# Causal attention times SiLU of a quantized gated FFN, plus residual

A Trainium2 kernel in raw Bass, and a series of changes to it. Each change is traced through the code, then its result is given.

The kernel handles `B` = 4 batches, with the first and last written out and the middle ones in a `Fori` loop on every engine. The Tensor engine does the projections and feed-forward products in hi/lo `F32R` splits, and the row-maximum scores, transposed scores and value products, walking `NG` = 4 head groups of `SLOTS` = 10 slots. The Scalar engine does Exp, Tanh and PSUM copies, the Vector engine does layer norm, maxima, subtractions and gating, GpSimd masks and splits, and the Sync and Scalar queues move data through DRAM scratch. All matrix results share the eight banks of `ps`, and bank `MI` holds in turn hidden tiles, the transposed maxima of groups 1 to 3 and the `project_down` sums. Only counting semaphores order the engines, most waits naming a running count over batches, groups or slots.

## The inputs

The reference program's inputs, by name, type and shape:

~~~text
L0_attn_x: float32 [4, 512, 256]
L0_attn_Wq: float32 [256, 256]
L0_attn_Wk: float32 [256, 256]
L0_attn_Wv: float32 [256, 256]
L0_attn_Wo: float32 [256, 256]
L0_ffn_wq_gate: int32 [704, 256]
L0_ffn_s_gate: float32 [704]
L0_ffn_wq_up: int32 [704, 256]
L0_ffn_s_up: float32 [704]
L0_ffn_wq_down: int32 [256, 704]
L0_ffn_s_down: float32 [256]
~~~

## The kernel

This version passes the check below.

~~~python
from contextlib import ExitStack
import concourse.bass as bass
from concourse import mybir
ALU = mybir.AluOpType
ACT = mybir.ActivationFunctionType
F32 = mybir.dt.float32
F32R = mybir.dt.float32r
BF16 = mybir.dt.bfloat16
I32 = mybir.dt.int32
P = 128
B, T, D = 4, 512, 256
NH, HD = 16, 16
HID = 704
KD = D // P
TT = T // P
HT = -(-HID // P)
HIDP = HT * P
GH = 4
NG = NH // GH
HH = NH // 2
UNITS = GH * TT
SLOTS = 10
RC = T // HD
ROWC = 3 * HD
EPS = 1e-5
ZERO_POINT = 128.0
SCALE = float(HD) ** -0.5
NEG = -1e38
LOWEST = -3e38
MAGIC = float(0x5F3759DF)
NEWTON = 4
LN_STEPS = 2 * TT + 3 + 3 * NEWTON
SM0, SM1, ST0, ST1, BZ, GA, GB, MI = range(8)
MAX_RING = ((SM0, SM1, ST0, ST1), (SM0, SM1, GA))
ST_RING = (GB, ST0, ST1)
QK_BANKS = (GA, SM0, GA, SM1)
TILE_SLOTS = {m: [divmod(4 * (m - 1) + q, SLOTS) for q in range(4)] for m in range(1, HT)}
def max_bank(g, k):
    ring = MAX_RING[g // 2]
    return ring[(SLOTS * g + k) % 4] if g < 2 else ring[k % 3]
def slot_blocks(k):
    if k < GH:
        return [(k, 0, 0)]
    if k < 2 * GH:
        return [(k - GH, 1, 0), (k - GH, 3, 3 * P)]
    return [(2 * (k - 2 * GH), 2, 0), (2 * (k - 2 * GH) + 1, 2, 2 * P)]
SLOT_OF = {(a, j): (k, c) for k in range(SLOTS) for a, j, c in slot_blocks(k)}
def max_blocks(k):
    return [(a, TT - 1 - j, c) for a, j, c in slot_blocks(k)]
def build(nc, x, wqkvT, woT, wgT, wuT, wdT, sg, su, sd, out):
    with ExitStack() as ctx:
        def sb(name, shape, dt=F32):
            return ctx.enter_context(nc.sbuf_tensor(name, shape, dt))
        def sem(name):
            return ctx.enter_context(nc.semaphore(name))
        ps = ctx.enter_context(nc.psum_tensor("ps", [P, 8, 512], F32))
        qp = sb("qp", [P, NH, T], F32R)
        kp = sb("kp", [P, NH, T], F32R)
        pt = sb("pt", [P, SLOTS, T])
        vt = sb("vt", [P, TT, NH, HD + 1])
        xin = sb("xin", [P, TT, D])
        xh = sb("xh", [P, KD, T], F32R)
        xl = sb("xl", [P, KD, T], F32R)
        wh = sb("wh", [P, KD, 3 * D], F32R)
        wl = sb("wl", [P, KD, 3 * D], F32R)
        woh = sb("woh", [P, KD, D], F32R)
        wol = sb("wol", [P, KD, D], F32R)
        guh = sb("guh", [P, 2, KD, HIDP], F32R)
        gul = sb("gul", [P, 2, KD, HIDP], F32R)
        wdh = sb("wdh", [P, HT, D], F32R)
        wdl = sb("wdl", [P, HT, D], F32R)
        hh = sb("hh", [P, HT, T], F32R)
        hl = sb("hl", [P, HT, T], F32R)
        xn = sb("xn", [P, TT, D])
        zbuf = sb("zbuf", [P, 3, T])
        zs = zbuf[:, 0, :]
        zc = zbuf[:, 1, :]
        lc = zbuf[:, 2, :]
        rl = sb("rl", [P, RC])
        zh = sb("zh", [P, 2, T], F32R)
        zl = sb("zl", [P, 2, T], F32R)
        act = sb("act", [P, 2, T])
        u = sb("u", [P, TT, D])
        fth = sb("fth", [P, D])
        tri = sb("tri", [P, T], BF16)
        ident = sb("ident", [P, P])
        sdb = sb("sdb", [P, D])
        cn = sb("cn", [P, P])
        ctr = sb("ctr", [32, P], F32R)
        mx = sb("mx", [P, UNITS])
        stats = sb("stats", [P, TT, 6])
        mv = sb("mv", [P, TT, 2])
        nw = sb("nw", [P, 4, TT])
        nwi = sb("nwi", [P, 2, TT], I32)
        sgt = sb("sgt", [P, 3, HT])
        hsg = sb("hsg", [P, HT])
        qk_dram = nc.dram_tensor("qk_scratch", [2, 2, HH, 2, HD, T], F32, kind="Internal").ap()
        z_dram = nc.dram_tensor("z_scratch", [NG, P, T], F32, kind="Internal").ap()
        rl_dram = nc.dram_tensor("rl_scratch", [2, HH, T], F32, kind="Internal").ap()
        zero_dram = nc.dram_tensor("zero_scratch", [2, HH, T], F32, kind="Internal").ap()
        x_loaded = sem("x_loaded")
        wqkv_loaded, wo_loaded, gu_loaded, wd_loaded = map(
            sem, ("wqkv_loaded", "wo_loaded", "gu_loaded", "wd_loaded"))
        sc_loaded, sd_loaded, zero_stored = map(sem, ("sc_loaded", "sd_loaded", "zero_stored"))
        qk_stored = [sem(f"qk_stored_{c}") for c in range(4)]
        pack_loaded = [sem("pack_loaded_a"), sem("pack_loaded_b")]
        c_loaded = sem("c_loaded")
        z_stored = sem("z_stored")
        l_loaded = [sem("l_loaded_a"), sem("l_loaded_b")]
        rl_stored = sem("rl_stored")
        z_loaded = [sem("z_loaded_a"), sem("z_loaded_b")]
        res_loaded, out_stored = sem("res_loaded"), sem("out_stored")
        consts, pool_step, gu_float, wd_float = map(sem, ("consts", "pool_step", "gu_float", "wd_float"))
        qp_zero, kp_zero, kp_ones, dve_const = map(sem, ("qp_zero", "kp_zero", "kp_ones", "dve_const"))
        hi_done, lo_done, sc_step = map(sem, ("hi_done", "lo_done", "sc_step"))
        ln_step, xn_done, xt_ready, xhi_done, xlo_done = map(
            sem, ("ln_step", "xn_done", "xt_ready", "xhi_done", "xlo_done"))
        qk_ready, qhi_done, qlo_done, v_ready, v_done = map(
            sem, ("qk_ready", "qhi_done", "qlo_done", "v_ready", "v_done"))
        gu_ready, tanh_done, gate_done, h_done, hhi_done, hlo_done = map(
            sem, ("gu_ready", "tanh_done", "gate_done", "h_done", "hhi_done", "hlo_done"))
        f_ready, f_done, fth_done, u_done = map(sem, ("f_ready", "f_done", "fth_done", "u_done"))
        sm_ready, max_done, cn_done, ct_ready, ct_copied = map(
            sem, ("sm_ready", "max_done", "cn_done", "ct_ready", "ct_copied"))
        st_ready, exp_done, mask_done, pv_done, z_copied = map(
            sem, ("st_ready", "exp_done", "mask_done", "pv_done", "z_copied"))
        rl_done, zn_done, zhi_done, o_ready, o_used, out_done = map(
            sem, ("rl_done", "zn_done", "zhi_done", "o_ready", "o_used", "out_done"))
        zlo_done = [sem("zlo_done_a"), sem("zlo_done_b")]
        stage = [act[:], xn[:].rearrange("p i d -> p (i d)").rearrange("p (s n) -> p s n", s=2)] * 2
        flat = pt[:].rearrange("p s n -> p (s n)")
        n_qkv, n_o, n_gu = KD * 3 * D, KD * D, 2 * KD * HIDP
        raw_qkv = flat[:, 0:n_qkv]
        raw_o = flat[:, n_qkv:n_qkv + n_o]
        raw_gu = flat[:, n_qkv + n_o:n_qkv + n_o + n_gu]
        raw_d = zbuf[:].rearrange("p a n -> p (a n)")
        def first(b):
            return isinstance(b, int) and b == 0
        def last(b):
            return isinstance(b, int) and b == B - 1
        def carry(engine, register):
            engine.reg_alu(register, register, 1, ALU.bitwise_or)
        block = ctx.enter_context(nc.Block())
        @block.sync
        def _(sp):
            sp.dma_start(xin[:], x[0].rearrange("(i p) d -> p i d", p=P)).then_inc(x_loaded, 16)
            sp.dma_start(raw_qkv.rearrange("p (k n) -> p k n", k=KD),
                         wqkvT.rearrange("(k p) n -> p k n", p=P)).then_inc(wqkv_loaded, 16)
            g4 = raw_gu.bitcast(I32).rearrange("p (w k n) -> p w k n", w=2, k=KD)
            sp.dma_start(g4[:, 0], wgT.rearrange("(k p) n -> p k n", p=P)).then_inc(gu_loaded, 16)
            sp.dma_start(g4[:, 1], wuT.rearrange("(k p) n -> p k n", p=P)).then_inc(gu_loaded, 16)
            sp.dma_start(raw_o.rearrange("p (k n) -> p k n", k=KD),
                         woT.rearrange("(k p) n -> p k n", p=P)).then_inc(wo_loaded, 16)
            sp.dma_start(sgt[:, 0, :], sg).then_inc(sc_loaded, 16)
            sp.dma_start(sgt[:, 1, :], su).then_inc(sc_loaded, 16)
            sp.dma_start(sdb[:], sd.rearrange("(a d) -> a d", a=1).to_broadcast([P, D])).then_inc(sd_loaded, 16)
            sp.wait_ge(qp_zero, 1)
            sp.dma_start(zero_dram, qp[64:66, 0:HH, :].bitcast(F32)).then_inc(zero_stored, 16)
            sp.wait_ge(kp_zero, 1)
            sp.wait_ge(dve_const, 1)
            sp.dma_start(kp[ROWC:ROWC + 2, :, :].bitcast(F32), u[0:HD, :, :]).then_inc(kp_ones, 16)
            sp.dma_start(raw_d.bitcast(I32).rearrange("p (m n) -> p m n", m=HT),
                         wdT.rearrange("(m p) n -> p m n", p=P)).then_inc(wd_loaded, 16)
            sp.wait_ge(zero_stored, 16)
            sp.wait_ge(kp_ones, 16)
            def store_z(b, g):
                sp.wait_ge(z_copied, NG * b + g + 1)
                sp.dma_start(z_dram[g], zs).then_inc(z_stored, 16)
                sp.wait_ge(z_stored, 16 * (NG * b + g + 1))
            def load_z(b, g):
                half, part = g // 2, 64 * (g % 2)
                if g == 0 and not first(b):
                    sp.wait_ge(zlo_done[1], b)
                if g == 2:
                    sp.wait_ge(zlo_done[0], b + 1)
                rows = z_dram[g].rearrange("(a r) n -> a r n", a=GH)
                sp.dma_start(zbuf[part:part + 64, 1, :], rows[:, 0:HD, :]).then_inc(z_loaded[half], 16)
            def load_sums(b, half):
                if half == 1:
                    sp.wait_ge(rl_stored, 16 * (2 * b + 1))
                elif not first(b):
                    sp.wait_ge(rl_stored, 32 * b)
                sums = z_dram[2 * half:2 * half + 2].rearrange("g (a r) (d c) -> (g a) r d c", a=GH, c=RC)
                sp.dma_start(rl[:], sums[:, HD, :, :]).then_inc(l_loaded[half], 16)
            def rl_trip(b, half):
                sp.wait_ge(rl_done, 2 * b + half + 1)
                sp.dma_start(rl_dram[half], rl[:]).then_inc(rl_stored, 16)
                sp.wait_ge(rl_stored, 16 * (2 * b + half + 1))
                sp.dma_start(lc, rl_dram[half].rearrange("h (o n) -> h o n", o=1).to_broadcast([HH, HD, T])
                             ).then_inc(z_loaded[half], 16)
            def c_rows(b, g):
                sp.wait_ge(ct_copied, NG * b + g + 1)
                sp.dma_start(qp[ROWC:ROWC + 2, GH * g:GH * (g + 1), :].bitcast(F32),
                             ctr[:].bitcast(F32)).then_inc(c_loaded, 16)
            def store_out(b, p):
                sp.wait_ge(out_done, 2 * b + p + 1)
                sp.dma_start(out[b].rearrange("(i p) d -> p i d", p=P)[:, 2 * p:2 * p + 2, :],
                             xin[:, 2 * p:2 * p + 2, :]).then_inc(out_stored, 16)
            def stack(b, half):
                heads = slice(HH * half, HH * (half + 1))
                if not first(b):
                    sp.wait_ge(st_ready, NG * SLOTS * b - (0 if half else 2 * SLOTS))
                for c in (2 * half, 2 * half + 1):
                    sp.wait_ge(qk_stored[c], 32 * (b + 1))
                for w, buf, both, again in ((0, qp, 0, 2 * HD), (1, kp, HD, 0)):
                    sp.dma_start(buf[both:both + 2 * HD, heads, :].bitcast(F32),
                                 qk_dram[w, half].rearrange("h s d n -> (s d) h n")).then_inc(pack_loaded[half], 16)
                    sp.dma_start(buf[again:again + HD, heads, :].bitcast(F32),
                                 qk_dram[w, half, :, 0].rearrange("h d n -> d h n")).then_inc(pack_loaded[half], 16)
                sp.dma_start(qp[ROWC:ROWC + 2, heads, :].bitcast(F32), zero_dram).then_inc(pack_loaded[half], 16)
            def batch(b):
                if not first(b):
                    store_z(b - 1, 3)
                    load_sums(b - 1, 1)
                stack(b, 1)
                if not first(b):
                    load_z(b - 1, 2)
                    load_z(b - 1, 3)
                    rl_trip(b - 1, 1)
                c_rows(b, 0)
                if first(b):
                    sp.wait_ge(xn_done, TT)
                else:
                    store_out(b - 1, 0)
                    store_out(b - 1, 1)
                    sp.wait_ge(out_stored, 32 * b)
                sp.dma_start(xin[:], x[B - 1 if last(b) else b + 1].rearrange("(i p) d -> p i d", p=P)
                             ).then_inc(x_loaded, 16)
                c_rows(b, 1)
                c_rows(b, 2)
                store_z(b, 0)
                load_z(b, 0)
                c_rows(b, 3)
                store_z(b, 1)
                load_z(b, 1)
                load_sums(b, 0)
                if not last(b):
                    sp.wait_ge(xn_done, TT * (b + 2))
                    sp.dma_start(xin[:], x[b].rearrange("(i p) d -> p i d", p=P)).then_inc(res_loaded, 16)
                rl_trip(b, 0)
                store_z(b, 2)
                if not last(b):
                    stack(b + 1, 0)
            stack(0, 0)
            batch(0)
            with sp.Fori(1, B - 1) as b:
                batch(b)
            batch(B - 1)
            store_z(B - 1, 3)
            load_sums(B - 1, 1)
            load_z(B - 1, 2)
            load_z(B - 1, 3)
            rl_trip(B - 1, 1)
            store_out(B - 1, 0)
            store_out(B - 1, 1)
            sp.wait_ge(out_stored, 32 * B)
        @block.tensor
        def _(pe):
            def split3(dst, lh, ll, rh, rl, start, stop):
                nc.tensor.matmul(dst, lh, rh, start=start, stop=False)
                nc.tensor.matmul(dst, lh, rl, start=False, stop=False)
                return nc.tensor.matmul(dst, ll, rh, start=False, stop=stop)
            def transpose_x(b):
                pe.wait_ge(xn_done, TT * (b + 1))
                if not first(b):
                    pe.wait_ge(max_done, NG * SLOTS * b)
                for k in range(KD):
                    for i in range(TT):
                        last = nc.tensor.transpose(ps[:, SM0 + k, i * P:(i + 1) * P],
                                                   xn[:, i, k * P:(k + 1) * P], ident[:])
                    last.then_inc(xt_ready, 1)
            def project_qk(b, c):
                if c == 0:
                    pe.wait_ge(xlo_done, KD * (b + 1))
                    if first(b):
                        pe.wait_ge(hi_done, 1)
                        pe.wait_ge(lo_done, 1)
                if c == 2:
                    pe.wait_ge(qlo_done, 4 * b + 1)
                col = (c % 2) * D + (c // 2) * P
                for k in range(KD):
                    mm = split3(ps[:, QK_BANKS[c], :], wh[:, k, col:col + P], wl[:, k, col:col + P],
                                xh[:, k, :], xl[:, k, :], k == 0, k == KD - 1)
                mm.then_inc(qk_ready, 1)
            def project_v(b):
                for n in range(2):
                    for i in (2 * n, 2 * n + 1):
                        for k in range(KD):
                            rows = slice(i * P, (i + 1) * P)
                            dst = ps[:, ST0 + n, (i % 2) * D:(i % 2 + 1) * D]
                            last = split3(dst, xh[:, k, rows], xl[:, k, rows], wh[:, k, 2 * D:], wl[:, k, 2 * D:],
                                          k == 0, k == KD - 1)
                    last.then_inc(v_ready, 1)
            def gate_up(b, m, between=None):
                banks = (GA, GB) if m % 2 == 0 else (MI, BZ)
                if m == 0 and first(b):
                    pe.wait_ge(hi_done, 4)
                    pe.wait_ge(lo_done, 4)
                if m == 0:
                    pe.wait_ge(qlo_done, 4 * b + 3)
                if m == 1 and not first(b):
                    pe.wait_ge(f_done, TT * b)
                if m >= 2:
                    pe.wait_ge(h_done, HT * b + m - 1)
                cols = slice(m * P, (m + 1) * P)
                for w in range(2):
                    if w == 1 and m == 0 and not first(b):
                        pe.wait_ge(exp_done, NG * SLOTS * b)
                    if w == 1 and m == 1 and not first(b):
                        pe.wait_ge(z_copied, NG * b)
                    if w == 1 and m == HT - 1:
                        pe.wait_ge(ct_copied, NG * b + 1)
                    for k in range(KD):
                        last = split3(ps[:, banks[w], :], guh[:, w, k, cols], gul[:, w, k, cols],
                                      xh[:, k, :], xl[:, k, :], k == 0, k == KD - 1)
                        if between and (w, k) != (1, 1):
                            between(2 * w + k)
                last.then_inc(gu_ready, 1)
                if between:
                    between(3)
            def maxima_slot(b, g, k):
                if k == 0 and g % 2 == 0:
                    pe.wait_ge(pack_loaded[g // 2], 16 * 5 * (b + 1))
                if k == 0 and first(b) and g == 0:
                    pe.wait_ge(kp_ones, 16)
                n = SLOTS * g + k
                if g == 0 and k == 1:
                    pe.wait_ge(qlo_done, 4 * b + 4)
                if g == 0 and k == 2:
                    pe.wait_ge(v_done, 2 * b + 2)
                if g == 1 and k in (6, 7) and not first(b):
                    pe.wait_ge(o_used, 2 * (b - 1) + k - 5)
                if g == 2 and k == 2:
                    pe.wait_ge(h_done, HT * b + 5)
                depth = len(MAX_RING[g // 2])
                if g < 2 and n >= depth:
                    pe.wait_ge(max_done, NG * SLOTS * b + n - depth + 1)
                if g >= 2 and (g, k) != (2, 2):
                    before = {0: (g - 1, 6 if g == 2 else 9), 1: (g - 1, 7 if g == 2 else 7), 2: (g - 1, 8)}
                    pg, pk = before[k] if k < depth else (g, k - depth)
                    pe.wait_ge(max_done, NG * SLOTS * b + SLOTS * pg + pk + 1)
                for a, i, c in max_blocks(k):
                    h, w = GH * g + a, (i + 1) * P
                    last = nc.tensor.matmul(ps[:, max_bank(g, k), c:c + w], qp[:, h, i * P:(i + 1) * P],
                                            kp[:, h, 0:w], start=True, stop=True)
                last.then_inc(sm_ready, 1)
            def transpose_c(b, g):
                pe.wait_ge(cn_done, 2 * (NG * b + g + 1))
                if g < 2:
                    pe.wait_ge(h_done, HT * b + (4 if g == 0 else HT))
                else:
                    pe.wait_ge(f_done, TT * b + g - 1)
                dst = ps[:, BZ, 0:P] if g == 0 else ps[:, MI, 0:P]
                nc.tensor.transpose(dst, cn[:], ident[:]).then_inc(ct_ready, 1)
            def project_out(b, over_maxima=True):
                for half in range(2):
                    pe.wait_ge(zlo_done[half], b + 1)
                if over_maxima:
                    pe.wait_ge(max_done, NG * SLOTS * (b + 1) + 14)
                for n in range(2):
                    for i in (2 * n, 2 * n + 1):
                        rows = slice(i * P, (i + 1) * P)
                        for k in range(2):
                            dst = ps[:, SM0 + n, (i % 2) * D:(i % 2 + 1) * D]
                            last = split3(dst, zh[:, k, rows], zl[:, k, rows], woh[:, k, :], wol[:, k, :],
                                          k == 0, k == 1)
                    last.then_inc(o_ready, 1)
            def scores_slot(b, g, k):
                if k == 0:
                    pe.wait_ge(c_loaded, 16 * (NG * b + g + 1))
                n = SLOTS * g + k
                if n == 0:
                    pe.wait_ge(h_done, HT * b + 5)
                elif n < 3:
                    pe.wait_ge(max_done, NG * SLOTS * b + 2 * SLOTS - 2 + n)
                else:
                    pe.wait_ge(exp_done, NG * SLOTS * b + n - 2)
                blocks = slot_blocks(k)
                for a, j, c in blocks:
                    h = GH * g + a
                    last = nc.tensor.matmul(ps[:, ST_RING[n % 3], c:c + T - j * P], kp[:, h, j * P:(j + 1) * P],
                                            qp[:, h, j * P:], start=True, stop=True)
                last.then_inc(st_ready, 1)
            def values(b, g, js, stage):
                if js[0] == 0 and g == 0:
                    pe.wait_ge(h_done, HT * (b + 1))
                elif js[0] == 0:
                    pe.wait_ge(z_copied, NG * b + g)
                pe.wait_ge(mask_done, SLOTS * (NG * b + g) + (4, 8, 10)[stage])
                for j in js:
                    for a in range(GH):
                        k, c = SLOT_OF[a, j]
                        last = nc.tensor.matmul(ps[32 * a:32 * a + HD + 1, BZ, j * P:],
                                                vt[:, j, GH * g + a, :], pt[:, k, c:c + T - j * P],
                                                start=(j == 0), stop=(j == 2))
                last.then_inc(pv_done, 1)
            def project_down(b, i, ms):
                if ms[0] == 0 and i == 0:
                    pe.wait_ge(hlo_done, HT * (b + 1))
                    if first(b):
                        pe.wait_ge(hi_done, 5)
                        pe.wait_ge(lo_done, 5)
                elif ms[0] == 0:
                    pe.wait_ge(f_done, TT * b + i)
                if ms[0] == 0 and i + 1 < NG:
                    pe.wait_ge(ct_copied, NG * b + i + 2)
                rows = slice(i * P, (i + 1) * P)
                for m in ms:
                    mm = split3(ps[:, MI, 0:D], hh[:, m, rows], hl[:, m, rows], wdh[:, m, :], wdl[:, m, :],
                                m == 0, m == HT - 1)
                if ms[-1] == HT - 1:
                    mm.then_inc(f_ready, 1)
            def batch(b):
                def last_values(q):
                    if q == 0:
                        values(b - 1, 3, (1, 3), 1)
                    if q == 1:
                        values(b - 1, 3, (2,), 2)
                gate_up(b, 0, None if first(b) else last_values)
                project_v(b)
                for m in range(1, HT):
                    gate_up(b, m, lambda q: maxima_slot(b, *TILE_SLOTS[m][q]))
                    if m == HT - 2:
                        if not first(b):
                            project_out(b - 1)
                        transpose_c(b, 0)
                for g in range(NG):
                    for k in range(SLOTS):
                        scores_slot(b, g, k)
                        if g + 2 < NG:
                            maxima_slot(b, g + 2, k)
                        if g and k == 1:
                            values(b, g - 1, (1, 3), 1)
                        if k == 2 and g + 1 < NG:
                            transpose_c(b, g + 1)
                        if k >= 4:
                            project_down(b, g, (k - 4,))
                        if g and k == 4:
                            values(b, g - 1, (2,), 2)
                        if not last(b) and g == 3 and k in (2, 4, 6, 8):
                            project_qk(b + 1, k // 2 - 1)
                    values(b, g, (0,), 0)
                    if g == 2 and not last(b):
                        transpose_x(b + 1)
            pe.wait_ge(consts, 2)
            transpose_x(0)
            for c in range(4):
                project_qk(0, c)
            batch(0)
            with pe.Fori(1, B - 1) as b:
                batch(b)
            batch(B - 1)
            values(B - 1, 3, (1, 3), 1)
            values(B - 1, 3, (2,), 2)
            project_out(B - 1, over_maxima=False)
        @block.scalar
        def _(act_e):
            act_e.wait_ge(wqkv_loaded, 16)
            nc.scalar.copy(wh[:].rearrange("p k n -> p (k n)"), raw_qkv).then_inc(hi_done, 1)
            act_e.wait_ge(wo_loaded, 16)
            nc.scalar.copy(woh[:].rearrange("p k n -> p (k n)"), raw_o).then_inc(hi_done, 1)
            def split_gu_hi():
                for w in range(2):
                    act_e.wait_ge(gu_float, w + 1)
                    nc.scalar.copy(guh[:, w].rearrange("p k n -> p (k n)"),
                                   raw_gu[:, w * KD * HIDP:(w + 1) * KD * HIDP]).then_inc(hi_done, 1)
            def split_x(b):
                for k in range(KD):
                    act_e.wait_ge(xt_ready, KD * b + k + 1)
                    if k == 0 and not first(b):
                        act_e.wait_ge(v_ready, 2 * b)
                        act_e.wait_ge(gu_ready, HT * b)
                    nc.scalar.copy(xh[:, k, :], ps[:, SM0 + k, :]).then_inc(xhi_done, 1)
            def chunk_hi(b, c):
                act_e.wait_ge(qk_ready, 4 * b + c + 1)
                if c < 2 and not first(b):
                    act_e.wait_ge(pack_loaded[0], 80 * b)
                    act_e.wait_ge(pack_loaded[1], 80 * b)
                if c == 0 and not first(b):
                    act_e.wait_ge(hlo_done, HT * b)
                if c == 1:
                    act_e.wait_ge(xt_ready, KD * (b + 1))
                if c >= 2:
                    act_e.wait_ge(qk_stored[c - 2], 32 * (b + 1))
                nc.scalar.copy(stage[c][:, 0, :].bitcast(F32R), ps[:, QK_BANKS[c], :]).then_inc(qhi_done, 1)
            def store_qk(b, c):
                act_e.wait_ge(qlo_done, 4 * b + c + 1)
                for s in range(2):
                    act_e.dma_start(qk_dram[c % 2, c // 2, :, s], stage[c][:, s, :]).then_inc(qk_stored[c], 16)
            def copy_c(b, g):
                n = NG * b + g + 1
                act_e.wait_ge(ct_ready, n)
                if g or not first(b):
                    act_e.wait_ge(c_loaded, 16 * (n - 1))
                src = ps[0:32, BZ, 0:P] if g == 0 else ps[0:32, MI, 0:P]
                nc.scalar.copy(ctr[:], src).then_inc(ct_copied, 1)
            def copy_z(b, g):
                act_e.wait_ge(pv_done, 3 * (NG * b + g + 1))
                if g or not first(b):
                    act_e.wait_ge(z_stored, 16 * (NG * b + g))
                nc.scalar.copy(zs, ps[:, BZ, :]).then_inc(z_copied, 1)
            def ffn_tanh(b, i):
                act_e.wait_ge(f_done, TT * b + i + 1)
                if i or not first(b):
                    act_e.wait_ge(u_done, TT * b + i)
                nc.scalar.activation(fth[:], u[:, i, :], ACT.Tanh, scale=0.5).then_inc(fth_done, 1)
            def batch(b):
                if not first(b):
                    ffn_tanh(b - 1, TT - 1)
                    copy_z(b - 1, NG - 1)
                for m in range(HT):
                    if m == 1:
                        for n in range(2):
                            act_e.wait_ge(v_ready, 2 * b + n + 1)
                            nc.scalar.copy(vt[:, 2 * n:2 * n + 2, :, 0:HD],
                                           ps[:, ST0 + n, :].rearrange("p (i h d) -> p i h d", i=2, d=HD)
                                           ).then_inc(v_done, 1)
                    if m == HT - 1:
                        copy_c(b, 0)
                    act_e.wait_ge(gu_ready, HT * b + m + 1)
                    if m >= 2:
                        act_e.wait_ge(hlo_done, HT * b + m - 1)
                    if m == 0:
                        act_e.wait_ge(qk_stored[2], 32 * (b + 1))
                    if m == 0 and first(b):
                        act_e.wait_ge(sc_step, 1)
                    gbank = GA if m % 2 == 0 else MI
                    nc.scalar.activation(act[:, m % 2, :], ps[:, gbank, :], ACT.Tanh,
                                         scale=hsg[:, m:m + 1]).then_inc(tanh_done, 1)
                if first(b):
                    act_e.wait_ge(wd_float, 1)
                    nc.scalar.copy(wdh[:].rearrange("p m n -> p (m n)"), raw_d).then_inc(hi_done, 1)
                    act_e.wait_ge(lo_done, 5)
                for g in range(NG):
                    for k in range(SLOTS):
                        act_e.wait_ge(st_ready, SLOTS * (NG * b + g) + k + 1)
                        if k in (0, 4, 8) and not (first(b) and g == 0):
                            act_e.wait_ge(pv_done, 3 * (NG * b + g) - 2 + k // 4)
                        nc.scalar.activation(pt[:, k, :], ps[:, ST_RING[(SLOTS * g + k) % 3], :], ACT.Exp,
                                             scale=SCALE).then_inc(exp_done, 1)
                        if k == 1 and g:
                            ffn_tanh(b, g - 1)
                        if k == 2 and g + 1 < NG:
                            copy_c(b, g + 1)
                        if k == 6 and g:
                            copy_z(b, g - 1)
                        if g == 3 and not last(b):
                            if k == 0:
                                split_x(b + 1)
                            if k in (3, 5, 7, 9):
                                chunk_hi(b + 1, (k - 3) // 2)
                            if k in (5, 7, 9):
                                store_qk(b + 1, (k - 5) // 2)
                if not last(b):
                    store_qk(b + 1, 3)
            split_x(0)
            for c in range(4):
                if c == 2:
                    split_gu_hi()
                chunk_hi(0, c)
                if c:
                    store_qk(0, c - 1)
            store_qk(0, 3)
            batch(0)
            with act_e.Fori(1, B - 1) as b:
                batch(b)
            batch(B - 1)
            ffn_tanh(B - 1, TT - 1)
            copy_z(B - 1, NG - 1)
        @block.gpsimd
        def _(pool):
            spare = pool.alloc_register("pool_spare")
            pool.reg_mov(spare, 1)
            nc.gpsimd.memset(ident[:], 0.0).then_inc(pool_step, 1)
            nc.gpsimd.memset(tri[:], 0.0).then_inc(pool_step, 1)
            pool.wait_ge(pool_step, 2)
            nc.gpsimd.affine_select(out=ident[:], in_=ident[:], compare_op=ALU.not_equal, fill=1.0, base=0,
                                    pattern=[[-1, P]], channel_multiplier=1).then_inc(consts, 1)
            nc.gpsimd.affine_select(out=tri[:, T - P:], in_=tri[:, T - P:], compare_op=ALU.is_ge, fill=NEG,
                                    base=0, pattern=[[-1, P]], channel_multiplier=1).then_inc(consts, 1)
            pool.wait_ge(consts, 2)
            nc.gpsimd.memset(qp[:].bitcast(F32), 0.0).then_inc(qp_zero, 1)
            nc.gpsimd.memset(kp[:].bitcast(F32), 0.0).then_inc(kp_zero, 1)
            for w in range(2):
                pool.wait_ge(gu_loaded, 32)
                part = raw_gu[:, w * KD * HIDP:(w + 1) * KD * HIDP]
                nc.gpsimd.tensor_scalar(part, part.bitcast(I32), -ZERO_POINT, 1.0, ALU.add, ALU.mult).then_inc(gu_float, 1)
            pool.wait_ge(qp_zero, 1)
            pool.wait_ge(kp_zero, 1)
            pool.wait_ge(gu_float, 2)
            def split_z(b, half):
                n = 2 * b + half
                pool.wait_ge(zn_done, n + 1)
                if half == 0 and not first(b):
                    pool.wait_ge(o_ready, 2 * b)
                carry(pool, spare)
                nc.gpsimd.tensor_scalar(zh[:, half, :], zc, 1.0, 1.0, ALU.mult, ALU.mult).then_inc(zhi_done, 1)
                pool.wait_ge(zhi_done, n + 1)
                nc.gpsimd.tensor_tensor(zl[:, half, :], zc, zh[:, half, :].bitcast(F32),
                                        ALU.subtract).then_inc(zlo_done[half], 1)
            def batch(b):
                for m in range(HT):
                    if m in (0, 4) and not first(b):
                        split_z(b - 1, m // 4)
                    pool.wait_ge(h_done, HT * b + m + 1)
                    if m == 0 and not first(b):
                        pool.wait_ge(f_ready, TT * b)
                    carry(pool, spare)
                    nc.gpsimd.tensor_scalar(hh[:, m, :], act[:, m % 2, :], 1.0, 1.0, ALU.mult, ALU.mult).then_inc(hhi_done, 1)
                    pool.wait_ge(hhi_done, HT * b + m + 1)
                    nc.gpsimd.tensor_tensor(hl[:, m, :], act[:, m % 2, :], hh[:, m, :].bitcast(F32),
                                            ALU.subtract).then_inc(hlo_done, 1)
                if first(b):
                    pool.wait_ge(wd_loaded, 16)
                    nc.gpsimd.tensor_scalar(raw_d, raw_d.bitcast(I32), -ZERO_POINT, 1.0, ALU.add, ALU.mult).then_inc(wd_float, 1)
                for g in range(NG):
                    for k in range(SLOTS):
                        pool.wait_ge(exp_done, SLOTS * (NG * b + g) + k + 1)
                        blocks = pt[:, k, :].rearrange("p (a c) -> p a c", c=P)
                        step = (4, 3, 2)[k // GH]
                        diag = blocks[:, 0:4:step, :] if k >= GH else blocks[:, 0:1, :]
                        carry(pool, spare)
                        nc.gpsimd.affine_select(out=diag, in_=diag, compare_op=ALU.is_ge, fill=0.0, base=0,
                                                pattern=[[0, diag.shape[1]], [1, P]],
                                                channel_multiplier=-1).then_inc(mask_done, 1)
            batch(0)
            with pool.Fori(1, B - 1) as b:
                batch(b)
            batch(B - 1)
            split_z(B - 1, 0)
            split_z(B - 1, 1)
            pool.wait_ge(consts, spare)
        @block.vector
        def _(dve):
            spare = dve.alloc_register("dve_spare")
            dve.reg_mov(spare, 1)
            nc.vector.memset(u[0:HD, :, :], 1.0).then_inc(dve_const, 1)
            nc.vector.memset(vt[:, :, :, HD:HD + 1], 1.0).then_inc(dve_const, 1)
            nc.vector.memset(cn[:], 0.0).then_inc(dve_const, 1)
            def newton(b):
                s = [LN_STEPS * b]
                def step(ins, wait=True):
                    s[0] = s[0] + 1
                    ins.then_inc(ln_step, 1)
                    if wait:
                        dve.wait_ge(ln_step, s[0])
                dve.wait_ge(x_loaded, 16 * (b + 1))
                if not first(b):
                    dve.wait_ge(qk_stored[3], 32 * b)
                for i in range(TT):
                    step(nc.vector.bn_stats(stats[:, i, :], xin[:, i, :]), i == TT - 1)
                carry(dve, spare)
                for i in range(TT):
                    step(nc.vector.bn_aggr(mv[:, i, :], stats[:, i, :]), i == TT - 1)
                v, y, t = nw[:, 0, :], nw[:, 1, :], nw[:, 2, :]
                step(nc.vector.tensor_scalar(v, mv[:, :, 1], EPS, None, ALU.add))
                step(nc.vector.tensor_scalar(nwi[:, 0, :], v.bitcast(I32), 1, None, ALU.logical_shift_right))
                step(nc.vector.tensor_scalar(y.bitcast(I32), nwi[:, 0, :], -1.0, MAGIC, ALU.mult, ALU.add))
                for _ in range(NEWTON):
                    step(nc.vector.tensor_tensor(t, y, y, ALU.mult))
                    step(nc.vector.scalar_tensor_tensor(t, t, -0.5, v, ALU.mult, ALU.mult))
                    step(nc.vector.scalar_tensor_tensor(y, t, 1.5, y, ALU.add, ALU.mult))
                for i in range(TT):
                    nc.vector.tensor_scalar(xn[:, i, :], xin[:, i, :], mv[:, i, 0:1], nw[:, 1, i:i + 1],
                                            ALU.subtract, ALU.mult).then_inc(xn_done, 1)
            def split_gu_lo():
                for w in range(2):
                    dve.wait_ge(hi_done, 3 + w)
                    nc.vector.tensor_tensor(gul[:, w].rearrange("p k n -> p (k n)"),
                                            raw_gu[:, w * KD * HIDP:(w + 1) * KD * HIDP],
                                            guh[:, w].rearrange("p k n -> p (k n)").bitcast(F32),
                                            ALU.subtract).then_inc(lo_done, 1)
            def invert_sums(b, half):
                if half or not first(b):
                    dve.wait_ge(zn_done, 2 * b + half)
                dve.wait_ge(l_loaded[half], 16 * (b + 1))
                nc.vector.reciprocal(rl[:], rl[:]).then_inc(rl_done, 1)
            def norm_z(b, half):
                dve.wait_ge(z_loaded[half], 48 * (b + 1))
                nc.vector.tensor_tensor(zc, zc, lc, ALU.mult).then_inc(zn_done, 1)
            def hidden(b, m):
                gbank, ubank = (GA, GB) if m % 2 == 0 else (MI, BZ)
                a = act[:, m % 2, :]
                n = HT * b + m + 1
                dve.wait_ge(tanh_done, n)
                nc.vector.scalar_tensor_tensor(a, a, 1.0, ps[:, gbank, :], ALU.add, ALU.mult).then_inc(gate_done, 1)
                dve.wait_ge(gate_done, n)
                nc.vector.scalar_tensor_tensor(a, ps[:, ubank, :], sgt[:, 2, m:m + 1], a,
                                               ALU.mult, ALU.mult).then_inc(h_done, 1)
            def maxima(b, g, k):
                dve.wait_ge(sm_ready, SLOTS * (NG * b + g) + k + 1)
                if k == 0 and (g or not first(b)):
                    dve.wait_ge(cn_done, 2 * (NG * b + g))
                carry(dve, spare)
                for a, i, c in max_blocks(k):
                    w = (i + 1) * P
                    s = ps[:, max_bank(g, k), c:c + w]
                    n = TT * a + i
                    last = nc.vector.tensor_tensor_reduce(s, s, tri[:, T - w:], 1.0, LOWEST, ALU.add, ALU.max,
                                                          mx[:, n:n + 1])
                last.then_inc(max_done, 1)
            def negate(b, g):
                n = NG * b + g + 1
                dve.wait_ge(max_done, SLOTS * n)
                if g or not first(b):
                    dve.wait_ge(ct_ready, n - 1)
                nc.vector.tensor_scalar(cn[:, 0:UNITS].bitcast(F32R), mx[:], -1.0, None, ALU.mult).then_inc(cn_done, 1)
                dve.wait_ge(cn_done, 2 * n - 1)
                nc.vector.scalar_tensor_tensor(cn[:, UNITS:2 * UNITS], mx[:], -1.0, cn[:, 0:UNITS],
                                               ALU.mult, ALU.subtract).then_inc(cn_done, 1)
            def finish(b):
                for n in range(2):
                    k = 2 * b + n + 1
                    dve.wait_ge(o_ready, k)
                    un = u[:, 2 * n:2 * n + 2, :]
                    nc.vector.scalar_tensor_tensor(un, ps[:, SM0 + n, :].rearrange("p (i d) -> p i d", i=2), 0.5, un,
                                                   ALU.mult, ALU.mult).then_inc(o_used, 1)
                    dve.wait_ge(o_used, k)
                    yield_wait(b, n)
                    nc.vector.tensor_tensor(xin[:, 2 * n:2 * n + 2, :], xin[:, 2 * n:2 * n + 2, :], un,
                                            ALU.add).then_inc(out_done, 1)
            def yield_wait(b, n):
                if n == 0:
                    if isinstance(b, int) and b == B - 1:
                        dve.wait_ge(x_loaded, 16 * (B + 1))
                    else:
                        dve.wait_ge(res_loaded, 16 * (b + 1))
            def scale_f(b, i):
                dve.wait_ge(f_ready, TT * b + i + 1)
                if i == 0:
                    if first(b):
                        dve.wait_ge(sd_loaded, 16)
                        dve.wait_ge(kp_ones, 16)
                    else:
                        dve.wait_ge(out_done, 2 * b)
                nc.vector.tensor_tensor(u[:, i, :], ps[:, MI, 0:D], sdb[:], ALU.mult).then_inc(f_done, 1)
            def gate_f(b, i):
                dve.wait_ge(fth_done, TT * b + i + 1)
                nc.vector.scalar_tensor_tensor(u[:, i, :], fth[:], 1.0, u[:, i, :],
                                               ALU.add, ALU.mult).then_inc(u_done, 1)
            def split_x(b):
                for k in range(KD):
                    dve.wait_ge(xhi_done, KD * b + k + 1)
                    nc.vector.tensor_tensor(xl[:, k, :], ps[:, SM0 + k, :], xh[:, k, :].bitcast(F32),
                                            ALU.subtract).then_inc(xlo_done, 1)
            def chunk_lo(b, c):
                dve.wait_ge(qhi_done, 4 * b + c + 1)
                nc.vector.tensor_tensor(stage[c][:, 1, :].bitcast(F32R), ps[:, QK_BANKS[c], :], stage[c][:, 0, :],
                                        ALU.subtract).then_inc(qlo_done, 1)
            def batch(b):
                if not first(b):
                    scale_f(b - 1, TT - 1)
                    gate_f(b - 1, TT - 1)
                    norm_z(b - 1, 0)
                hidden(b, 0)
                for m in range(1, HT):
                    for g, k in TILE_SLOTS[m]:
                        maxima(b, g, k)
                        if (g, k) == (0, SLOTS - 1):
                            negate(b, 0)
                    hidden(b, m)
                    if not first(b):
                        if m == 1:
                            invert_sums(b - 1, 1)
                        if m == 3:
                            norm_z(b - 1, 1)
                        if m == 4:
                            finish(b - 1)
                negate(b, 1)
                if first(b):
                    dve.wait_ge(hi_done, 5)
                    nc.vector.tensor_tensor(wdl[:].rearrange("p m n -> p (m n)"), raw_d,
                                            wdh[:].rearrange("p m n -> p (m n)").bitcast(F32),
                                            ALU.subtract).then_inc(lo_done, 1)
                for g in range(NG):
                    for k in range(SLOTS):
                        if g + 2 < NG:
                            maxima(b, g + 2, k)
                        if g and k == 0:
                            scale_f(b, g - 1)
                        if g and k == 3:
                            gate_f(b, g - 1)
                    if g + 2 < NG:
                        negate(b, g + 2)
                    if g == 2 and not last(b):
                        newton(b + 1)
                if not last(b):
                    split_x(b + 1)
                    chunk_lo(b + 1, 0)
                    chunk_lo(b + 1, 1)
                    chunk_lo(b + 1, 2)
                invert_sums(b, 0)
                if not last(b):
                    chunk_lo(b + 1, 3)
            dve.wait_ge(hi_done, 1)
            nc.vector.tensor_tensor(wl[:].rearrange("p k n -> p (k n)"), raw_qkv,
                                    wh[:].rearrange("p k n -> p (k n)").bitcast(F32),
                                    ALU.subtract).then_inc(lo_done, 1)
            dve.wait_ge(hi_done, 2)
            nc.vector.tensor_tensor(wol[:].rearrange("p k n -> p (k n)"), raw_o,
                                    woh[:].rearrange("p k n -> p (k n)").bitcast(F32),
                                    ALU.subtract).then_inc(lo_done, 1)
            newton(0)
            split_x(0)
            for c in range(4):
                if c == 2:
                    split_gu_lo()
                chunk_lo(0, c)
            dve.wait_ge(sc_loaded, 32)
            nc.vector.tensor_scalar(hsg[:], sgt[:, 0, :], 0.5, None, ALU.mult).then_inc(sc_step, 1)
            dve.wait_ge(sc_step, 1)
            nc.vector.tensor_tensor(sgt[:, 2, :], hsg[:], sgt[:, 1, :], ALU.mult).then_inc(sc_step, 1)
            dve.wait_ge(sc_step, 2)
            dve.wait_ge(dve_const, 3)
            batch(0)
            with dve.Fori(1, B - 1) as b:
                batch(b)
            dve.wait_ge(consts, spare)
            batch(B - 1)
            scale_f(B - 1, TT - 1)
            gate_f(B - 1, TT - 1)
            norm_z(B - 1, 0)
            invert_sums(B - 1, 1)
            norm_z(B - 1, 1)
            finish(B - 1)
def kernel(**inputs):
    import numpy as np
    import concourse.bacc as bacc
    from concourse.bass_utils import run_bass_kernel_spmd as run
    a = {k.replace("L0_", ""): np.asarray(v) for k, v in inputs.items()}
    pad = HIDP - HID
    arrays = {
        "x": a["attn_x"],
        "wqkvT": np.ascontiguousarray(np.concatenate([a["attn_Wq"], a["attn_Wk"], a["attn_Wv"]]).T),
        "woT": np.ascontiguousarray(a["attn_Wo"].T),
        "wgT": np.pad(a["ffn_wq_gate"].T, ((0, 0), (0, pad))),
        "wuT": np.pad(a["ffn_wq_up"].T, ((0, 0), (0, pad))),
        "wdT": np.pad(a["ffn_wq_down"].T, ((0, pad), (0, 0))),
        "sg": np.ascontiguousarray(np.pad(a["ffn_s_gate"], (0, pad)).reshape(HT, P).T),
        "su": np.ascontiguousarray(np.pad(a["ffn_s_up"], (0, pad)).reshape(HT, P).T),
        "sd": a["ffn_s_down"],
    }
    nc = bacc.Bacc("TRN2", target_bir_lowering=False, num_devices=1)
    aps = [nc.dram_tensor(f"in_{n}", v.shape, mybir.dt.from_np(v.dtype), kind="ExternalInput").ap()
           for n, v in arrays.items()]
    out = nc.dram_tensor("out_0", (B, T, D), F32, kind="ExternalOutput").ap()
    build(nc, *aps, out)
    r = run(nc, [{f"in_{n}": v for n, v in arrays.items()}], core_ids=[0])
    return r.results[0]["out_0"]
~~~

## The check

Each version is built for the chip and then run in the instruction-level simulator with its race detector on. The run must end, and the outputs must be finite and agree with the reference within bounds. A version can fail by a data race (a PSUM bank conflict among them), a semaphore race, a deadlock, NaN or inf, wrong values, a read of memory that it has not written, or a refusal by the build. The simulator fills memory that was never written with NaN and refuses most reads of bytes that still belong to an earlier tile.

## Change 1, to the kernel above

~~~diff
--- before.py
+++ after.py
@@ -34,6 +34,7 @@
 MAX_RING = ((SM0, SM1, ST0, ST1), (SM0, SM1, GA))
 ST_RING = (GB, ST0, ST1)
 QK_BANKS = (GA, SM0, GA, SM1)
+CT = slice(2 * P, 3 * P)
 TILE_SLOTS = {m: [divmod(4 * (m - 1) + q, SLOTS) for q in range(4)] for m in range(1, HT)}
 def max_bank(g, k):
     ring = MAX_RING[g // 2]
@@ -348,9 +349,7 @@
                 pe.wait_ge(cn_done, 2 * (NG * b + g + 1))
                 if g < 2:
                     pe.wait_ge(h_done, HT * b + (4 if g == 0 else HT))
-                else:
-                    pe.wait_ge(f_done, TT * b + g - 1)
-                dst = ps[:, BZ, 0:P] if g == 0 else ps[:, MI, 0:P]
+                dst = ps[:, BZ, 0:P] if g == 0 else ps[:, MI, CT]
                 nc.tensor.transpose(dst, cn[:], ident[:]).then_inc(ct_ready, 1)
             def project_out(b, over_maxima=True):
                 for half in range(2):
@@ -402,8 +401,6 @@
                         pe.wait_ge(lo_done, 5)
                 elif ms[0] == 0:
                     pe.wait_ge(f_done, TT * b + i)
-                if ms[0] == 0 and i + 1 < NG:
-                    pe.wait_ge(ct_copied, NG * b + i + 2)
                 rows = slice(i * P, (i + 1) * P)
                 for m in ms:
                     mm = split3(ps[:, MI, 0:D], hh[:, m, rows], hl[:, m, rows], wdh[:, m, :], wdl[:, m, :],
@@ -431,7 +428,7 @@
                             maxima_slot(b, g + 2, k)
                         if g and k == 1:
                             values(b, g - 1, (1, 3), 1)
-                        if k == 2 and g + 1 < NG:
+                        if k == 3 and g + 1 < NG:
                             transpose_c(b, g + 1)
                         if k >= 4:
                             project_down(b, g, (k - 4,))
@@ -492,7 +489,7 @@
                 act_e.wait_ge(ct_ready, n)
                 if g or not first(b):
                     act_e.wait_ge(c_loaded, 16 * (n - 1))
-                src = ps[0:32, BZ, 0:P] if g == 0 else ps[0:32, MI, 0:P]
+                src = ps[0:32, BZ, 0:P] if g == 0 else ps[0:32, MI, CT]
                 nc.scalar.copy(ctr[:], src).then_inc(ct_copied, 1)
             def copy_z(b, g):
                 act_e.wait_ge(pv_done, 3 * (NG * b + g + 1))
@@ -538,10 +535,10 @@
                             act_e.wait_ge(pv_done, 3 * (NG * b + g) - 2 + k // 4)
                         nc.scalar.activation(pt[:, k, :], ps[:, ST_RING[(SLOTS * g + k) % 3], :], ACT.Exp,
                                              scale=SCALE).then_inc(exp_done, 1)
-                        if k == 1 and g:
+                        if k == 3 and g + 1 < NG:
+                            copy_c(b, g + 1)
+                        if k == 2 and g:
                             ffn_tanh(b, g - 1)
-                        if k == 2 and g + 1 < NG:
-                            copy_c(b, g + 1)
                         if k == 6 and g:
                             copy_z(b, g - 1)
                         if g == 3 and not last(b):
~~~

The change moves the transposed columns of groups 1 to 3 to `CT` of bank `MI`, shifts `transpose_c`, `copy_c` and `ffn_tanh` by one slot, and drops two Tensor waits. Two things are to be checked: whether `project_down` stays off bank `MI` while `copy_c` reads it without the `ct_copied` wait, and whether `transpose_c` stays off it while `scale_f` reads without the `f_done` wait.

In group 0 the Tensor engine issues `transpose_c(b, g + 1)` at slot 3 and `project_down(b, g, (k - 4,))` from slot 4, the latter writing `ps[:, MI, 0:D]`. On the Scalar engine `copy_c(b, 1)` follows the Exp of slot 3 and reads `ps[0:32, MI, CT]`; its `ct_ready` wait covers the Tensor queue only through the transpose. Apart from `hi_done` 5, raised before the Exps, the Tensor engine's remaining link to Scalar progress in these slots is `scores_slot`, which waits for `exp_done` 2, 3 and 4 at slots 4, 5 and 6 of batch 0. The fourth Exp precedes `copy_c`, so the products for m = 0, 1 and 2 can be written during the read. The columns are disjoint, but the Trainium skill's page "PSUM — Partial Sum Buffer" says engines collide per bank and 32-partition quadrant, whatever the bytes. Both touch partitions 0 to 31 of `MI`.

The second place is also broken. In group 1, `transpose_c(b, 2)` writes `MI` at slot 3 while `scale_f(b, 0)` may read it: in batch 0 `cn_done` 6 and `max_done` 31 are both reached before `scale_f`. The first fault is met earlier, in group 0.

Verdict: it fails with a data race.

Result: the version failed with a data race.

~~~text
PsumBankConflict: PSUM bank conflict (core 0): Activation READ(ps) and the earlier PE WRITE(ps) both use PSUM bank 7, partitions 0-31, and nothing orders them: the earlier instruction is PE instruction #184 and engine Activation is only synchronized with PE instructions through #170. Two engines may not access one 2048-byte PSUM bank within the same 32-partition quadrant at the same time, reads included and whether or not their bytes overlap (here partitions 0-127 on PE and 0-31 on Activation): the bank is one single-ported RAM per partition and the hardware does not arbitrate. On trn2 the NEFF runs to completion and NRT reports TRAINIUM_NC_ERROR_TYPE_PSUM_COLLISION (NRT_EXEC_COMPLETED_WITH_ERR, code 1004), a colliding read can return corrupted data and a colliding Activation or DVE write is mostly dropped; measured for every pairing of a PE write, an Activation read or write and a DVE read or write in one block, clean across quadrants and across banks. Order the two with a semaphore wait, or put them on different banks. (neuron-cc's scheduler fences such pairs, in a pass concourse does not run; Tile serializes the accesses to each PSUM bank.)
[cut]
~~~

## Change 2, to the kernel above

~~~diff
--- before.py
+++ after.py
@@ -786,22 +786,20 @@
                         newton(b + 1)
                 if not last(b):
                     split_x(b + 1)
-                    chunk_lo(b + 1, 0)
-                    chunk_lo(b + 1, 1)
-                    chunk_lo(b + 1, 2)
                 invert_sums(b, 0)
                 if not last(b):
-                    chunk_lo(b + 1, 3)
+                    for c in range(4):
+                        chunk_lo(b + 1, c)
+            newton(0)
             dve.wait_ge(hi_done, 1)
             nc.vector.tensor_tensor(wl[:].rearrange("p k n -> p (k n)"), raw_qkv,
                                     wh[:].rearrange("p k n -> p (k n)").bitcast(F32),
                                     ALU.subtract).then_inc(lo_done, 1)
+            split_x(0)
             dve.wait_ge(hi_done, 2)
             nc.vector.tensor_tensor(wol[:].rearrange("p k n -> p (k n)"), raw_o,
                                     woh[:].rearrange("p k n -> p (k n)").bitcast(F32),
                                     ALU.subtract).then_inc(lo_done, 1)
-            newton(0)
-            split_x(0)
             for c in range(4):
                 if c == 2:
                     split_gu_lo()
~~~

The change runs `newton(0)` and `split_x(0)` earlier in the Vector prologue and places `invert_sums(b, 0)` ahead of all four `chunk_lo` calls. Two things are to be checked: whether `l_loaded[0]` can reach the count `invert_sums` awaits before any `chunk_lo(b + 1, c)` raises `qlo_done`, and whether each `lo_done` count still stands for the buffers its waiters read, `wl` first and `wol` second.

`invert_sums(b, 0)` waits for `l_loaded[0]` at 16 * (b + 1), raised by `load_sums(b, 0)` on the Sync queue. That sits behind `c_rows(b, 3)` and `store_z(b, 1)`. The first needs `copy_c(b, 3)` at group 2 slot 2; the second needs `copy_z(b, 1)` at group 2 slot 6, fed by `values(b, 1, (2,), 2)` at group 2 slot 4. The earliest waits on `qlo_done` for batch b + 1 stand in group 3: `project_qk(b + 1, 2)` at slot 6 and `store_qk(b + 1, 0)` at slot 5. Everything the sums need is therefore queued ahead of them, and the `zn_done` count 2 * b comes from an earlier `norm_z` on the Vector queue itself.

In the prologue `newton(0)` needs only `x_loaded` from other queues. `split_x(0)` needs `xhi_done`, which the Scalar engine raises after `wh` and `woh` without awaiting `lo_done`. The Vector queue still raises `lo_done` for `wl`, then `wol`, then two `gul` halves, then `wdl`. So `project_qk` waiting for 1, `gate_up` for 4 and `project_down` for 5 get their buffers, and `project_out` follows the wait for 4.

Verdict: it passes the check.

Result: the version passed the check.

## Change 3, to the kernel above

~~~diff
--- before.py
+++ after.py
@@ -431,7 +431,7 @@
                             maxima_slot(b, g + 2, k)
                         if g and k == 1:
                             values(b, g - 1, (1, 3), 1)
-                        if k == 2 and g + 1 < NG:
+                        if k == 3 and g + 1 < NG:
                             transpose_c(b, g + 1)
                         if k >= 4:
                             project_down(b, g, (k - 4,))
~~~

The change issues `transpose_c(b, g + 1)` on the Tensor engine at slot 3 instead of slot 2, leaving `copy_c` after the Exp of slot 2. Two things are to be checked: whether the Tensor engine can reach `transpose_c` while the Scalar engine waits on `ct_ready` in `copy_c`, and whether `project_down` overwrites `MI` only after `ct_copied` shows that group's columns were read.

In group g the Scalar engine stops in `copy_c(b, g + 1)` after the Exps of slots 0 to 2. On its way to `transpose_c` at slot 3 the Tensor engine passes `scores_slot(b, g, 3)`, whose `exp_done` count asks only for the Exp of slot 0. For g = 0 and 1 it also passes `maxima_slot(b, g + 2, 3)`, which needs the Vector reduction of slot 0. The transpose then waits for `cn_done` from `negate(b, g + 1)`, queued before the Vector engine's group g. For g + 1 of 2 or 3 it also waits for `f_done`, from `scale_f(b, g - 1)` at slot 0, whose product ended in group g - 1. None of these needs the stopped copy, so `ct_ready` rises.

The copy for group g + 1 is number NG * b + g + 2 on `ct_copied`. `project_down(b, g, (0,))` at slot 4 waits for NG * b + i + 2 with i = g, exactly that count. It follows the transpose on the Tensor queue, and no instruction between them writes `MI`, so the columns are read before they are overwritten.

Verdict: it passes the check.

Result: the version passed the check.

## Change 4, on top of change 3

~~~diff
--- before.py
+++ after.py
@@ -431,7 +431,7 @@
                             maxima_slot(b, g + 2, k)
                         if g and k == 1:
                             values(b, g - 1, (1, 3), 1)
-                        if k == 3 and g + 1 < NG:
+                        if k == 2 and g + 1 < NG:
                             transpose_c(b, g + 1)
                         if k >= 4:
                             project_down(b, g, (k - 4,))
@@ -538,10 +538,10 @@
                             act_e.wait_ge(pv_done, 3 * (NG * b + g) - 2 + k // 4)
                         nc.scalar.activation(pt[:, k, :], ps[:, ST_RING[(SLOTS * g + k) % 3], :], ACT.Exp,
                                              scale=SCALE).then_inc(exp_done, 1)
-                        if k == 1 and g:
+                        if k == 3 and g + 1 < NG:
+                            copy_c(b, g + 1)
+                        if k == 2 and g:
                             ffn_tanh(b, g - 1)
-                        if k == 2 and g + 1 < NG:
-                            copy_c(b, g + 1)
                         if k == 6 and g:
                             copy_z(b, g - 1)
                         if g == 3 and not last(b):
~~~

The change returns `transpose_c` to slot 2 and, on the Scalar engine, moves `copy_c` to slot 3 and `ffn_tanh` to slot 2. Two things are to be checked: whether the Scalar engine can reach `copy_c` while `project_down` holds the Tensor engine on `ct_copied`, and whether `ffn_tanh` still gets `f_done` and raises `fth_done` without closing a cycle with `gate_f`.

In groups 0 to 2 `project_down(b, g, (0,))` holds the Tensor engine at slot 4 until `ct_copied` is NG * b + g + 2. By then it has issued the scores of slots 0 to 4 and, at slot 2, `transpose_c(b, g + 1)`. `copy_c(b, g + 1)` follows the Exp of slot 3, so its `st_ready` and `ct_ready` come from work already issued. Its `c_loaded` count, 16 * (NG * b + g + 1), is the one `scores_slot` passed at slot 0. The Scalar engine reaches the copy once `ffn_tanh` at slot 2 passes.

`ffn_tanh(b, g - 1)` waits for `f_done` TT * b + g, raised by `scale_f` at the Vector engine's slot 0 from a product that ended in group g - 1. Its `u_done` count is that of the previous `gate_f`. The matching `gate_f`, at Vector slot 3, waits for `fth_done`, so the chain runs one way. In group 3 `project_qk(b + 1, 0)` waits at slot 2 for `xlo_done`, which lies behind `gate_f(b, 2)`. The scores of slot 2 are issued before it in that iteration, so the Exp and `ffn_tanh(b, 2)` can run.

Verdict: it passes the check.

Result: the version passed the check.
